# A change to a kernel

A Trainium2 kernel in Tile for eight cores. Each change is traced through the code before it is run; then its result is given, and at the end why.

## The inputs

From the reference program:

~~~python
kernel_name = 'mk_conv_attn_hybrid_d2_conv_nhwc256_r2_bd814d'
~~~

The reference program's inputs, by name, type and shape, before any split over the cores:

~~~text
x: bfloat16 [4, 32, 32, 128]
L0_conv_Wq: bfloat16 [128, 128]
L0_conv_Wk: bfloat16 [128, 128]
L0_conv_Wv: bfloat16 [128, 128]
L0_conv_w_lr: bfloat16 [128]
L0_conv_w_forget: bfloat16 [128]
L0_conv_w_eta: bfloat16 [128]
L0_conv_w1_0: bfloat16 [128, 256]
L0_conv_w2_0: bfloat16 [256, 128]
L0_conv_w1_1: bfloat16 [128, 256]
L0_conv_w2_1: bfloat16 [256, 128]
L1_attn_Wt: bfloat16 [128, 32]
L1_attn_Wx: bfloat16 [128, 32]
L1_attn_bh: bfloat16 [32]
L1_attn_Wa: bfloat16 [32, 1]
L1_attn_ba: bfloat16 [1]
L1_ffn_Wr: bfloat16 [128, 8]
L1_ffn_br: bfloat16 [8]
L1_ffn_ln_g: bfloat16 [8, 128]
L1_ffn_ln_b: bfloat16 [8, 128]
L1_ffn_W1: bfloat16 [8, 128, 512]
L1_ffn_b1: bfloat16 [8, 512]
L1_ffn_W2: bfloat16 [8, 512, 128]
L1_ffn_b2: bfloat16 [8, 128]
~~~

## The kernel

This version passes the check below. Parts that the changes do not touch are left out, as marked.

~~~python
import math
import ml_dtypes
import numpy as np
import concourse.bass as bass
from concourse import mybir
AF = mybir.ActivationFunctionType
ALU = mybir.AluOpType
AX = mybir.AxisListType
BF = mybir.dt.bfloat16
F32 = mybir.dt.float32
PSUM = bass.MemoryType.PSUM
GC1 = math.sqrt(2.0 / math.pi)
GA = 0.044715
NT = 32
NEG = -30000.0
def input_shard_spec():
    return {"x": (("core_a", "core_b"), None, None, None)}
def _consts():
    p = np.arange(128)
    g4 = (p[:, None] // 4 == p[None, :] // 4).astype(np.float32) / 4.0
    lg = np.zeros((128, 4, 128), np.float32)
    for g in range(4):
# ... lines 23 to 33 left out
    for t in range(128):
        for r in range(32):
# ... lines 36 to 38 left out
            if t + o >= 144:
                msk[1, t, r, 3] = NEG
    return cf, cb, msk.reshape(2, 128, 128)
def kernel(tc, ins, outs):
    nc = tc.nc
    pe, ve, ac, gp, sp = nc.tensor, nc.vector, nc.scalar, nc.gpsimd, nc.sync
# ... lines 45 to 52 left out
    def powr(out, in_, pre, e):
        n = in_.shape[0]
        if e not in ph_:
            ph_[e] = cst.tile([128, 8], F32, name="pw%d" % len(ph_))
            gp.memset(ph_[e][:], e)
        if pre is not None:
            ve.tensor_scalar(out, in_, pre[0], None, pre[1])
            in_ = out
        gp.tensor_tensor(out, in_, ph_[e][0:n, 0 : in_.shape[1]], ALU.pow)
    def mm(out, lhsT, rhs, start, stop, skip=False):
        return pe.matmul(out, lhsT, rhs, start=start, stop=stop, skip_group_check=skip)
    with tc.tile_pool(name="cst", bufs=1) as cst:
        eyef = cst.tile([128, 128], F32, name="eyef")
        eyeb = cst.tile([128, 128], BF, name="eyeb")
        band = cst.tile([128, 160], BF, name="band")
        g4 = cst.tile([128, 128], F32, name="g4")
        lg = cst.tile([128, 4, 128], F32, name="lg")
        ind = cst.tile([128, 8, 32], F32, name="ind")
        maskt = cst.tile([128, 32, 4], F32, name="maskt")
        xall = cst.tile([128, 8, 128], BF, name="xall")
        xv = xf.rearrange("(j p) c -> p j c", p=128)
        wkx = cst.tile([128, 131], BF, name="wkx")
        wq = cst.tile([128, 128], BF, name="wq")
        wv = cst.tile([128, 128], BF, name="wv")
        w10 = cst.tile([128, 256], BF, name="w10")
        a_w = cst.tile([128, 2, 128], BF, name="a_w")
        b_w = cst.tile([128, 256], BF, name="b_w")
        d_w = cst.tile([128, 2, 128], BF, name="d_w")
        glp = cst.tile([64, 32, 2, 32], BF, name="glp")
        sp.dma_start(out=xall[:, 0:4, :], in_=xv[:, 0:4, :])
        ac.dma_start(out=xall[:, 4:8, :], in_=xv[:, 4:8, :])
        gp.dma_start(out=eyeb[:], in_=cb_d[:, 0:128])
        sp.dma_start(out=g4[:], in_=cf_d[:, 0:128])
        ac.dma_start(out=wkx[:, 0:128], in_=ins["L0_conv_Wk"][:, :])
# ... lines 87 to 89 left out
        ac.dma_start(out=wv[:], in_=ins["L0_conv_Wv"][:, :])
# ... lines 91 to 94 left out
        sp.dma_start(out=d_w[:], in_=ins["L0_conv_w2_1"].rearrange("(c p) d -> p c d", p=128))
        gp.memset(glp[:], 0.0)
        xown = cst.tile([128, 4, 128], BF, name="xown")
        xwin = cst.tile([128, 5, 128], BF, name="xwin")
        wt4 = cst.tile([128, 32], BF, name="wt4")
        wx4 = cst.tile([128, 32], BF, name="wx4")
        bh4 = cst.tile([128, 1], BF, name="bh4")
        wabd = cst.tile([128, 4], BF, name="wabd")
        w1 = cst.tile([128, 8, 512], BF, name="w1")
        w2 = cst.tile([128, 8, 4, 128], BF, name="w2")
        wr_b = cst.tile([128, 8], BF, name="wr_b")
        br_b = cst.tile([1, 8], BF, name="br_b")
        lngb = cst.tile([8, 2, 128], BF, name="lngb")
        b1r = cst.tile([32, 128], BF, name="b1r")
        b2r = cst.tile([1, 8, 128], BF, name="b2r")
        onesr = cst.tile([1, 128], BF, name="onesr")
# ... lines 111 to 138 left out
        ktok = cst.tile([128, 8, 128], BF, name="ktok")
        kT = cst.tile([128, 1024], BF, name="kT")
        kaT = cst.tile([128, 32, 32], BF, name="kaT")
        nvT = cst.tile([128, 1024], BF, name="nvT")
        xnT = cst.tile([128, 1024], BF, name="xnT")
        gnsb = cst.tile([128, 2], F32, name="gnsb")
        coef = lambda n, w=32: cst.tile([128, w], F32, name=n)
        sT, omf, eta, bt, b2, rb, rb2, soe, ooe = (coef(n) for n in ("sT", "omf", "eta", "bt", "b2", "rb", "rb2", "soe", "ooe"))
        al, bpre = coef("al", 33), coef("bpre", 33)
        kbT = cst.tile([128, 1024], BF, name="kbT")
        kvbT = cst.tile([128, 1024], BF, name="kvbT")
        cc_ = cst.tile([128, 8, 32], F32, name="cc")
        c2 = cst.tile([128, 8, 32], F32, name="c2")
        fw = cst.tile([128, 4, 256], BF, name="fw")
        fws = cst.tile([128, 4, 256], BF, name="fws")
        w1g = cst.tile([128, 8, 512], BF, name="w1g")
        gT = cst.tile([128, 8], F32, name="gT")
        bT = cst.tile([128, 8], BF, name="bT")
        v32 = lambda t: t[:].rearrange("p (t i) -> p t i", i=32)
        bc = lambda c, a, n: c[:, a : a + n, None].to_broadcast([128, n, 32])
        with tc.tile_pool(name="su", bufs=1) as su, tc.tile_pool(name="sups", bufs=1, space=PSUM) as sups:
            st = su.tile([128, 2, 6], F32, name="st")
            pxt = []
            for h in range(2):
                p = sups.tile([128, 512], BF, name="pxt%d" % h)
# ... lines 164 to 167 left out
            mv = su.tile([128, 2], F32, name="mv")
            ve.bn_aggr(mv[:], st[:])
            m2 = su.tile([128, 1], F32, name="m2")
            ve.tensor_tensor(m2[:], mv[:, 0:1], mv[:, 0:1], ALU.mult)
            ve.tensor_tensor(mv[:, 1:2], mv[:, 1:2], m2[:], ALU.add)
            pg = sups.tile([128, 2], F32, name="pg", tag="ps", bufs=1)
            mm(pg[:], g4[:], mv[:], True, True)
            gm = su.tile([128, 2], F32, name="gm")
            ve.tensor_copy(gm[:], pg[:])
            gm2 = su.tile([128, 1], F32, name="gm2")
            ve.tensor_tensor(gm2[:], gm[:, 0:1], gm[:, 0:1], ALU.mult)
            gv = su.tile([128, 1], F32, name="gv")
# ... lines 180 to 184 left out
            th = su.tile([128, 8, 3], F32, name="th")
            ss = su.tile([128, 8], F32, name="ss")
            pw = sups.tile([128, 8, 3], F32, name="pw")
            pks = []
            for h in range(2):
                pk = sups.tile([128, 4, 128], F32, name="pk%d" % h)
# ... lines 191 to 197 left out
            sq = su.tile([128, 4, 128], F32, name="sq")
            ac.activation(sq[:], pks[0][:], AF.Square)
            ve.reduce_sum(ss[:, 0:4], sq[:], AX.X)
            sq1 = su.tile([128, 128], F32, name="sq1")
            for j in range(4):
                ac.activation(sq1[:], pks[1][:, j, :], AF.Square, accum_out=ss[:, 4 + j : 5 + j])
            ac.activation(th[:], pw[:], AF.Tanh, scale=0.5)
            rs = su.tile([128, 8], F32, name="rs")
            powr(rs[:], ss[:], (1e-24, ALU.max), -0.5)
            pco = sups.tile([128, 4, 24], F32, name="pco", tag="ps", bufs=1)
            for g in range(4):
                mm(pco[:, g, :], lg[:, g, :], th[:].rearrange("p j k -> p (j k)"), True, True)
            for h in range(2):
                ve.tensor_tensor(ktok[:, 4 * h : 4 * h + 4, :], pks[h][:], rs[:, 4 * h : 4 * h + 4, None].to_broadcast([128, 4, 128]), ALU.mult)
                pkt = sups.tile([128, 512], BF, name="pkt%d" % h, tag="pkt", bufs=1)
                for j in range(4):
                    pe.transpose(pkt[:, 128 * j : 128 * j + 128], ktok[:, 4 * h + j, :], eyeb[:])
                ac.activation(kT[:, 512 * h : 512 * h + 512], pkt[:], AF.Copy)
            pcv = pco[:].rearrange("p g (j k) -> p k j g", k=3)
            r32 = lambda t: t.rearrange("p (j g) -> p j g", g=4)
            ve.tensor_scalar(r32(eta[:]), pcv[:, 2], 0.5, 2e-5, ALU.add, ALU.max)
            ve.tensor_scalar(r32(omf[:]), pcv[:, 1], -1.0, 0.5, ALU.mult, ALU.add)
            ve.tensor_scalar(r32(sT[:]), pcv[:, 0], 0.5, -0.1 * 2.0 / 4096.0, ALU.add, ALU.mult)
            for h in range(2):
                pv = sups.tile([128, 512], F32, name="pv", tag="pv", bufs=1)
# ... lines 223 to 225 left out
            e0 = su.tile([128, 32], F32, name="e0")
            e1 = su.tile([128, 32], F32, name="e1")
            zer = su.tile([128, 32], F32, name="zer")
# ... lines 229 to 241 left out
            ret = su.tile([128, 32], F32, name="ret")
            ve.reciprocal(ret[:], eta[:])
            def scaled(eng, b):
                s8, c8 = slice(8 * b, 8 * b + 8), slice(256 * b, 256 * b + 256)
                return [
                    lambda: eng.tensor_tensor(kaT[:, s8, :], v32(kT)[:, s8, :], bc(al, 8 * b, 8), ALU.mult),
                    lambda: eng.tensor_tensor(v32(kbT)[:, s8, :], v32(kT)[:, s8, :], bc(rb, 8 * b, 8), ALU.mult),
                    lambda: eng.tensor_tensor(nvT[:, c8], nvT[:, c8], kT[:, c8], ALU.add),
                    lambda: eng.tensor_tensor(v32(kvbT)[:, s8, :], v32(nvT)[:, s8, :], bc(rb, 8 * b, 8), ALU.mult),
                ]
            for f in scaled(ve, 0)[0:2]:
                f()
            ve.tensor_tensor(b2[:], bt[:], bt[:], ALU.mult)
            ve.tensor_tensor(soe[:], sT[:], ret[:], ALU.mult)
            ve.tensor_tensor(ooe[:], omf[:], ret[:], ALU.mult)
            for f in scaled(ve, 0)[2:4]:
# ... lines 258 to 260 left out
            indb = cst.tile([128, 8, 32], F32, name="indb")
            eb = cst.tile([128, 8, 32], F32, name="eb")
            fb = cst.tile([128, 8, 32], F32, name="fb")
            mm_ = cst.tile([128, 8, 32], F32, name="mm_")
# ... lines 265 to 268 left out
            gp.tensor_tensor(indb[:], ind[:], bpre[:, None, 1:33].to_broadcast([128, 8, 32]), ALU.mult)
            ve.tensor_tensor_scan(f2(mm_), f2(eb), f2(indb), 0.0, ALU.mult, ALU.add)
            ve.tensor_tensor_scan(f2(cc_), f2(fb), f2(mm_), 0.0, ALU.mult, ALU.add)
            ve.tensor_tensor(f2(c2), f2(cc_), f2(indb), ALU.subtract)
        ET = mybir.EngineType
        with (
            tc.tile_pool(name="sc", bufs=1) as sc,
            tc.tile_pool(name="scps", bufs=1, space=PSUM) as scps,
            tc.manual_schedule(engines={ET.PE, ET.Activation, ET.DVE, ET.Pool}),
        ):
            gc = sc.tile([128, 8, 1024], BF, name="gc")
            hist = sc.tile([128, 8, 256], BF, name="hist")
            def tk(shape):
                return scps.tile(shape, F32, name="tk", tag="tk", bufs=3)
            def glp_piece(b):
                t0 = max(1, 8 * b)
                n = 8 * b + 8 - t0
                pgl = tk([64, 8, 32])
                for t in range(t0, t0 + n):
                    for c in range(2):
                        mm(pgl[32 * c : 32 * c + 32, t - t0, :], kT[:, 32 * t - 32 : 32 * t], kT[:, 32 * t : 32 * t + 32], True, True)
                def fin():
                    for c in range(2):
                        rw = slice(32 * c, 32 * c + 32)
                        ve.tensor_tensor(
                            glp[rw, t0 : t0 + n, c, :], pgl[rw, 0:n, :], bpre[rw, t0 : t0 + n, None].to_broadcast([32, n, 32]), ALU.mult
                        )
                return fin
            def gram_piece(j, a, n):
                pgc = tk([128, 8, 32])
                mm(pgc[:, 0:n, :].rearrange("p a b -> p (a b)"), kT[:, 128 * j : 128 * j + 128], kT[:, 32 * a : 32 * (a + n)], True, True)
                raw = sc.tile([128, 8, 32], F32, name="graw", tag="graw", bufs=2)
                ac.activation(raw[:, 0:n, :], pgc[:, 0:n, :], AF.Copy)
                gp.tensor_tensor(
                    gc[:, j, 32 * a : 32 * (a + n)].rearrange("p (a b) -> p a b", b=32),
                    raw[:, 0:n, :],
                    c2[:, j, a - 1 : a + n - 1, None].to_broadcast([128, n, 32]),
                    ALU.mult,
                )
            pieces = []
            for t0 in range(0, NT, 8):
                for j in range(8):
                    a = max(t0, 4 * j + 2)
                    if a < t0 + 8:
                        pieces.append((j, a, t0 + 8 - a))
            npiece = 0
            ks = sc.tile([128, 8, 128], BF, name="ks")
            ABT = sc.tile([128, 2, 256], BF, name="ABT0")
            DT = sc.tile([128, 256], BF, name="DT0")
            A, B, D = a_w[:], b_w[:], d_w[:]
            p0 = tk([128, 512])
            p1_ = tk([128, 256])
            for c in range(2):
                mm(p0[:, 128 * c : 128 * c + 128], A[:, c, :], eyeb[:], True, True)
                mm(p0[:, 256 + 128 * c : 384 + 128 * c], B[:, 128 * c : 128 * c + 128], eyeb[:], True, True)
                mm(p1_[:, 128 * c : 128 * c + 128], D[:, c, :], eyeb[:], True, True)
            ac.activation(ABT[:].rearrange("p a b -> p (a b)"), p0[:], AF.Copy)
            ac.activation(DT[:], p1_[:], AF.Copy)
            vA = scps.tile([128, 256], F32, name="vA")[:]
            vB = scps.tile([128, 256], F32, name="vB")[:]
            def newpa():
                return scps.tile([128, 64], F32, name="pa", tag="pa", bufs=1)
            def pa_prefetch(pa, t):
                nh = (t - 2) // 4 + 1 if t >= 2 else 0
                ops = []
                for c in range(2):
                    o = pa[:, 32 * c : 32 * c + 32]
                    ops.append((o, w10[:, 128 * c : 128 * c + 128], kaT[:, t, :], c == 0, t == 0 and c == 1, True))
                for j in range(nh):
                    rows = 32 * ((t - 2) % 4 + 1) if j == nh - 1 else 128
                    for c in range(2):
                        o = pa[:, 32 * c : 32 * c + 32]
                        ops.append((o, hist[0:rows, j, 128 * c : 128 * c + 128], gc[0:rows, j, 32 * t : 32 * t + 32], False, False, True))
                return [lambda a=a: mm(*a) for a in ops]
            def st_(shape, name, dt=BF, bufs=2):
                return sc.tile(shape, dt, name=name, tag=name, bufs=bufs)
            K3 = 1.0 / (3 * GA)
            KAP = 6.0 * GC1 * GA
            glp_piece(0)()
            npiece = 0
            pool_extra = [f for b in range(1, 4) for f in scaled(gp, b)]
            pa = newpa()
            for f in pa_prefetch(pa, 0):
                f()
            flat = lambda x: x if len(x.shape) == 2 else x.rearrange("p a b -> p (a b)")
            todo = lambda n: tail.pop(n)() if n in tail else None
            tail = {}
            U = {"A": flat(A), "B": B, "D": flat(D)}
            us = sc.tile([128, 256], F32, name="us", tag="us", bufs=2)
            ve.tensor_scalar(us[:], U["D"], ooe[:, 0:1], None, ALU.mult)
            vD = None
            for t in range(NT):
                tok = slice(32 * t, 32 * t + 32)
                last = t == NT - 1
                rs_ = (t + 1) % 8 == 0
                g0 = st_([128, 64], "g0")
                ac.activation(g0[:], pa[:], AF.Gelu_apprx_tanh)
                y0 = st_([128, 64], "y0", F32)
                ac.activation(y0[:], pa[:], AF.Square)
                todo("gram")
                fin = glp_piece((t + 4) // 8) if t % 8 == 4 and t < 24 else None
                p1 = scps.tile([128, 32], F32, name="ph", tag="ph", bufs=1)
                mm(p1[:], eyeb[:], kbT[:, tok], True, False)
                for c in range(2):
                    mm(p1[:], U["A"][:, 128 * c : 128 * c + 128], g0[:, 32 * c : 32 * c + 32], False, c == 1)
                h1 = st_([128, 32], "h1")
                ve.tensor_scalar(h1[:], p1[:], b2[:, t : t + 1], None, ALU.mult)
                z0 = st_([128, 64], "z0", F32)
                ve.scalar_tensor_tensor(z0[:], y0[:], 1.0 / GA, pa[:], ALU.add, ALU.mult)
                v0 = st_([128, 64], "v0", F32)
                ve.scalar_tensor_tensor(v0[:], y0[:], K3, g0[:], ALU.add, ALU.mult)
                q0 = st_([128, 64], "q0", F32)
                ve.tensor_scalar(q0[:], v0[:], -0.5 * KAP, 0.5, ALU.mult, ALU.add)
                if fin:
                    fin()
                t1 = tk([32, 256])
                for c in range(2):
                    mm(t1[:, 128 * c : 128 * c + 128], g0[:, 32 * c : 32 * c + 32], eyeb[:], True, True)
                todo("Atr")
                g0t = st_([32, 256], "g0t")
                ac.activation(g0t[:], t1[:], AF.Copy)
                t0 = st_([128, 64], "t0", F32)
                ac.activation(t0[:], z0[:], AF.Tanh, scale=GC1 * GA)
                pb = scps.tile([128, 64], F32, name="pc", tag="pc", bufs=1)
                for c in range(2):
                    mm(pb[:, 32 * c : 32 * c + 32], U["B"][:, 128 * c : 128 * c + 128], h1[:], True, True)
                g1 = st_([128, 64], "g1")
                ac.activation(g1[:], pb[:], AF.Gelu_apprx_tanh)
                y1 = st_([128, 64], "y1", F32)
                ac.activation(y1[:], pb[:], AF.Square)
                todo("Btr")
                todo("Dtr")
                todo("DTc")
                p2 = scps.tile([128, 32], F32, name="ph", tag="ph", bufs=1)
                mm(p2[:], eyeb[:], kvbT[:, tok], True, False)
                for c in range(2):
                    mm(p2[:], U["A"][:, 128 * c : 128 * c + 128], g0[:, 32 * c : 32 * c + 32], False, False)
                for c in range(2):
                    mm(p2[:], U["D"][:, 128 * c : 128 * c + 128], g1[:, 32 * c : 32 * c + 32], False, c == 1)
                v1 = st_([128, 64], "v1", F32)
                ve.scalar_tensor_tensor(v1[:], y1[:], K3, g1[:], ALU.add, ALU.mult)
                z1 = st_([128, 64], "z1", F32)
                ve.scalar_tensor_tensor(z1[:], y1[:], 1.0 / GA, pb[:], ALU.add, ALU.mult)
                t1_ = st_([128, 64], "t1_", F32)
                ac.activation(t1_[:], z1[:], AF.Tanh, scale=GC1 * GA)
                if "ABTc" in tail:
                    ABT = tail["ABTc"]()
                AT, BT = ABT[:, 0, :], ABT[:, 1, :]
                tg = tk([32, 512])
                for c in range(2):
                    mm(tg[:, 128 * c : 128 * c + 128], g1[:, 32 * c : 32 * c + 32], eyeb[:], True, True)
                mm(tg[:, 384:512], h1[:], eyeb[:], True, True)
                pre = []
                if not last:
                    npa = newpa()
                    pre = pa_prefetch(npa, t + 1)
                for f in pre[: min(6, max(2, len(pre) - 2))]:
                    f()
                dh2 = st_([128, 32], "dh2")
                ve.tensor_scalar(dh2[:], p2[:], soe[:, t : t + 1], None, ALU.mult)
                q1 = st_([128, 64], "q1", F32)
                ve.tensor_scalar(q1[:], v1[:], -0.5 * KAP, 0.5, ALU.mult, ALU.add)
                d0 = st_([128, 64], "d0")
                ve.scalar_tensor_tensor(d0[:], t0[:], -1.0, q0[:], ALU.add, ALU.mult)
                pd1 = scps.tile([128, 64], F32, name="pc", tag="pc", bufs=1)
                for c in range(2):
                    mm(pd1[:, 32 * c : 32 * c + 32], DT[:, 128 * c : 128 * c + 128], dh2[:], True, True)
                p3 = scps.tile([128, 32], F32, name="ph", tag="ph", bufs=1)
                mm(p3[:], eyeb[:], dh2[:], True, False)
                mm(tg[:, 256:384], dh2[:], eyeb[:], True, True)
                gdh = st_([32, 512], "gdh")
                ac.activation(gdh[:], tg[:], AF.Copy)
                pd = tk([64, 128])
                mm(pd[:], d0[:], eyeb[:], True, True)
                d0t = st_([64, 128], "d0t")
                ac.activation(d0t[:], pd[:], AF.Identity, bias=bt[0:64, t : t + 1], scale=bt[0:64, t : t + 1])
                late = 2 if len(pre) > 2 else 0
                for f in pre[6 : len(pre) - late]:
                    f()
                e1_ = st_([128, 64], "e1_", F32)
                ve.scalar_tensor_tensor(e1_[:], t1_[:], -1.0, q1[:], ALU.add, ALU.mult)
                da1 = st_([128, 64], "da1")
                ve.scalar_tensor_tensor(da1[:], e1_[:], 1.0, pd1[:], ALU.add, ALU.mult)
                for c in range(2):
                    mm(p3[:], BT[:, 128 * c : 128 * c + 128], da1[:, 32 * c : 32 * c + 32], False, c == 1)
                dh1 = st_([128, 32], "dh1")
                ve.tensor_copy(dh1[:], p3[:])
                th_ = tk([32, 256])
                for c in range(2):
                    mm(th_[:, 128 * c : 128 * c + 128], da1[:, 32 * c : 32 * c + 32], eyeb[:], True, True)
                hd = st_([32, 256], "hd")
                ac.activation(hd[:], th_[:], AF.Copy, scale=rb2[0:32, t : t + 1])
                pd0 = scps.tile([64, 128], F32, name="pc", tag="pc", bufs=1)
                for c in range(2):
                    mm(pd0[32 * c : 32 * c + 32, :], dh1[:], AT[:, 128 * c : 128 * c + 128], True, True)
                td = tk([32, 128])
                mm(td[:], dh1[:], eyeb[:], True, True)
                dh1t = st_([32, 128], "dh1t")
                ac.activation(dh1t[:], td[:], AF.Copy)
                da0 = st_([64, 128], "da0", BF, 4)
                ve.tensor_tensor(da0[:], pd0[:], d0t[:], ALU.mult)
                for o, i in loads[2 * t : 2 * t + 2] if t < NT - 1 else loads[2 * t :]:
                    sp.dma_start(out=o, in_=i)
                for c in range(2):
                    sp.dma_start(
                        out=hist[32 * (t % 4) : 32 * (t % 4) + 32, t // 4, 128 * c : 128 * c + 128],
                        in_=da0[32 * c : 32 * c + 32, :],
                    )
                new = {n: st_([128, 256], "w" + n) for n in "ABD"}
                def upd(v, name):
                    w = new[name]
                    ve.scalar_tensor_tensor(w[:], U[name], ooe[:, t : t + 1], v, ALU.mult, ALU.add)
                    if rs_:
                        ve.tensor_scalar(w[:], w[:], bpre[:, t + 1 : t + 2], None, ALU.mult)
                pgd = tk([128, 256])
                for c in range(2):
                    mm(pgd[:, 128 * c : 128 * c + 128], gdh[:, 128 * c : 128 * c + 128], gdh[:, 256:384], True, True)
                for f in pre[len(pre) - late :] if late else []:
                    f()
                for c in range(2):
                    mm(vA[:, 128 * c : 128 * c + 128], g0t[:, 128 * c : 128 * c + 128], dh1t[:], t == 0 and c == 0, False, True)
                upd(vA, "A")
                vds = st_([128, 256], "vds", F32)
                ac.activation(vds[:], pgd[:], AF.Copy)
                gp.tensor_tensor(new["D"][:], us[:], vds[:], ALU.add)
                if rs_:
                    gp.tensor_scalar(new["D"][:], new["D"][:], bpre[:, t + 1 : t + 2], 0.0, ALU.mult, ALU.add)
                if not last:
                    mm(npa[:], da0[:], glp[:, t + 1].rearrange("p a b -> p (a b)"), False, True, True)
                mm(vB, gdh[:, 384:512], hd[:], t == 0, False, True)
                upd(vB, "B")
                if rs_ and not last:
                    for v in (vA, vB):
                        ac.activation(v, v, AF.Copy, scale=bpre[:, t + 1 : t + 2])
                tail = {}
                if not last:
                    if vD is None:
                        nvD = vds
                    else:
                        nvD = st_([128, 256], "vD", F32)
                        gp.tensor_tensor(nvD[:], vD[:], vds[:], ALU.add)
                    if rs_:
                        sc_ = st_([128, 256], "vD", F32)
                        gp.tensor_scalar(sc_[:], nvD[:], bpre[:, t + 1 : t + 2], 0.0, ALU.mult, ALU.add)
                        nvD = sc_
                    vD = nvD
                    us = st_([128, 256], "us", F32)
                    gp.tensor_scalar(us[:], new["D"][:], ooe[:, t + 1 : t + 2], 0.0, ALU.mult, ALU.add)
                    gp.tensor_tensor(us[:], us[:], vD[:], ALU.add)
                    for f in pool_extra[0:1]:
                        f()
                    del pool_extra[0:1]
                    if t == 10:
                        gp.tensor_tensor(ks[:], ktok[:], cc_[:, :, 31:32].to_broadcast([128, 8, 128]), ALU.mult)
                    hold = {}
                    def tr(p, n, i, new=new):
                        for c in range(2):
                            mm(p[:, 256 * i + 128 * c : 256 * i + 128 * c + 128], new[n][:, 128 * c : 128 * c + 128], eyeb[:], True, True)
                    DT = st_([128, 256], "DT")
                    def Dtr(hold=hold, tr=tr):
                        hold["D"] = tk([128, 256])
                        tr(hold["D"], "D", 0)
                    def DTc(DT=DT, hold=hold, t=t, rs_=rs_):
                        if rs_:
                            ac.activation(DT[:], hold["D"][:], AF.Copy)
                        else:
                            ac.activation(DT[:], hold["D"][:], AF.Copy, scale=b2[:, t + 1 : t + 2])
                    def Atr(tr=tr, hold=hold):
                        hold["p"] = tk([128, 512])
                        tr(hold["p"], "A", 0)
                    def Btr(tr=tr, hold=hold):
                        tr(hold["p"], "B", 1)
                    ABn = st_([128, 2, 256], "ABT")
                    def ABTc(ABn=ABn, hold=hold):
                        ac.activation(ABn[:].rearrange("p a b -> p (a b)"), hold["p"][:], AF.Copy)
                        return ABn
                    tail = {"DTc": DTc, "Dtr": Dtr, "Atr": Atr, "Btr": Btr, "ABTc": ABTc}
                    if npiece < len(pieces):
                        tail["gram"] = lambda a=pieces[npiece]: gram_piece(*a)
                        npiece += 1
                    pa = npa
                U = new
            pf = tk([128, 256])
            for j in range(8):
                mm(pf[:], ks[:, j, :], hist[:, j, :], j == 0, j == 7)
            ve.tensor_copy(fw[:, 1, :], U["A"][:])
            gp.tensor_copy(fw[:, 3, :], U["D"][:])
            ac.activation(fw[:, 2, :], U["B"][:], AF.Copy)
            ve.scalar_tensor_tensor(fw[:, 0, :], w10[:], al[:, 32:33], pf[:], ALU.mult, ALU.add)
        rest(tc, nc, locals())
def rest(tc, nc, L):
    pe, ve, ac, gp, sp = nc.tensor, nc.vector, nc.scalar, nc.gpsimd, nc.sync
    powr = L["powr"]
    mm, ins, outs, cst = L["mm"], L["ins"], L["outs"], L["cst"]
    eyeb, eyef, fw, fws, gnsb = L["eyeb"], L["eyef"], L["fw"], L["fws"], L["gnsb"]
    xown, xwin, wq = L["xown"], L["xwin"], L["wq"]
    NW = 544
    with tc.tile_pool(name="r", bufs=1) as r, tc.tile_pool(name="rps", bufs=1, space=PSUM) as rps:
        big = lambda shape=(128, 512), dt=F32: rps.tile(list(shape), dt, name="big", tag="big", bufs=4)
        acc_ = lambda shape=(128, 512), dt=F32: rps.tile(list(shape), dt, name="acc_", tag="acc_", bufs=4)
        f3 = lambda t: t.rearrange("p a b -> p (a b)")
        mine = r.tile([128, 512], BF, name="mine")
        every = r.tile([128, 8, 512], BF, name="every")
# ... lines 572 to 577 left out
        xwT = r.tile([128, NW], BF, name="xwT")
        ac.activation(xwT[:], pxw[:, 0:NW], AF.Identity, bias=gnsb[:, 1:2], scale=gnsb[:, 0:1])
        qtok = r.tile([128, 5, 128], BF, name="qtok")
        qs = r.tile([128, 5], F32, name="qs")
        qr = r.tile([128, 5], F32, name="qr")
# ... lines 583 to 588 left out
        sq = r.tile([128, 4, 128], F32, name="sq2")
        sq4 = r.tile([32, 128], F32, name="sq4")
        ac.activation(sq[:], pq[:], AF.Square)
        ac.activation(sq4[:], pq4[:], AF.Square, accum_out=qs[0:32, 4:5])
        ve.reduce_sum(qs[:, 0:4], sq[:], AX.X)
        powr(qr[:], qs[:], (1e-24, ALU.max), -0.5)
        lngb, b1r, w1, w1g, gT, bT = L["lngb"], L["b1r"], L["w1"], L["w1g"], L["gT"], L["bT"]
        pgb = big([128, 2, 8], BF)
# ... lines 597 to 602 left out
        b1s = r.tile([128, 32], F32, name="b1s")
# ... lines 604 to 610 left out
        qT = r.tile([128, NW], BF, name="qT")
# ... lines 612 to 618 left out
        b1f = r.tile([128, 32], F32, name="b1f")
        ve.tensor_tensor(b1f[:], pbb[:], b1s[:], ALU.add)
        wrf = r.tile([128, 8], F32, name="wrf")
# ... lines 622 to 624 left out
        brs = r.tile([128, 8], F32, name="brs")
        ve.tensor_copy(brs[:], pbr[:])
        qp = r.tile([128, 192], BF, name="qp")
        gp.memset(qp[:], 0.0)
        mv = r.tile([128, 5, 2], F32, name="mv2")
        ve.memset(mv[:], 1.0)
        qeye = r.tile([128, 128], BF, name="qeye")
        ve.tensor_scalar(qeye[:], eyeb[:], 0.25, None, ALU.mult)
        with tc.collective(replica_groups=[list(range(8))], shared_outs=[every[:]], sems=1) as col:
            (recv,) = col.sems
            col.remote_dma_broadcast_einops(every[:], mine[:], remote_sem=recv, repeat="R p f -> S p R f")
            col.wait_inc(recv, 16, acquire=[every[:]])
        def mean(i, eng):
            pm = big([128, 256])
            for b in range(4):
                mm(pm[:], qeye[:], every[:, 2 * b + i // 2, 256 * (i % 2) : 256 * (i % 2) + 256], b == 0, b == 3)
            if eng is ac:
                ac.activation(fws[:, i, :], pm[:], AF.Copy)
            else:
                ve.tensor_copy(fws[:, i, :], pm[:])
            return fws[:, i, :]
        splits = [(0, 272), (272, 544)]
        def mlp_up(W, src, name):
            g = r.tile([128, 2, NW], BF, name=name)
            for a, b in splits:
                for c in range(2):
                    p = big([128, 272])
                    mm(p[:], W[:, 128 * c : 128 * c + 128], src[:, a:b], True, True)
                    ac.activation(g[:, c, a:b], p[:], AF.Gelu_apprx_tanh)
            return g
        W10 = mean(0, ac)
        A = mean(1, ve)
        g0 = mlp_up(W10, qT, "mg0")
        B = mean(2, ve)
        h1 = r.tile([128, NW], BF, name="mh1")
        for a, b in splits:
            p = big([128, 272])
            mm(p[:], eyeb[:], qT[:, a:b], True, False)
            for c in range(2):
                mm(p[:], A[:, 128 * c : 128 * c + 128], g0[:, c, a:b], False, c == 1)
            ve.tensor_copy(h1[:, a:b], p[:])
        D = mean(3, ve)
        g1 = mlp_up(B, h1, "mg1")
        dum = r.tile([1, 2], F32, name="dum")
        ac.activation(dum[0:1, 0:1], g1[0:1, 1, NW - 1 : NW], AF.Exp)
        pX = acc_([128, 4, 128])
        pX4 = acc_([32, 128])
        pO = [acc_([128, 2, 128]) for _ in range(2)]
        def tok_sum(dst, a, n, lhs_x, x_in, first, close):
            mm(dst, lhs_x, x_in, first, False, True)
            mm(dst, h1[:, a : a + n], eyeb[:], False, False, True)
            for c in range(2):
                mm(dst, g1[:, c, a : a + n], D[:, 128 * c : 128 * c + 128], False, close and c == 1, True)
        for w in range(5):
            n = wn[w]
            dst = pX[:, w, :] if w < 4 else pX4[:]
            tok_sum(dst, 128 * w, n, eyeb[0:n, 0:n], xwin[0:n, w, :], w in (0, 4), True)
        for g in range(4):
            tok_sum(pO[g // 2][:, g % 2, :], 16 + 128 * g, 128, eyeb[:], xown[:, g, :], g % 2 == 0, False)
        xlw = r.tile([128, 5, 128], BF, name="xlw")
        st = r.tile([128, 5, 6], F32, name="st2")
        rsd = r.tile([128, 5], F32, name="rsd")
        nmr = r.tile([128, 5], F32, name="nmr")
# ... lines 688 to 704 left out
        xlT = r.tile([128, NW], BF, name="xlT")
# ... lines 706 to 712 left out
        kk = r.tile([128, 160], BF, name="kk")
        ve.tensor_scalar(qp[:, 31:159], pqa[:], L["bh4"][:, 0:1], None, ALU.add)
        ac.activation(kk[:], pka[:], AF.Copy)
        R = 192
        H = r.tile([128, 32, R], BF, name="H")
        T = r.tile([128, 32, 128], BF, name="T")
        pe_ = big([128, 32, 4])
        def sub_ap(t, off, dims):
            a = t[:]
            return bass.AP(a.tensor, a.offset + off, [list(a.ap[0])] + dims)
        def hadd(eng, r0, n):
            dst = sub_ap(H, r0 * (R + 1), [[R + 1, n], [32, 5], [1, 32]])
            i0 = sub_ap(qp, r0, [[1, n], [32, 5], [1, 32]])
            i1 = sub_ap(kk, r0, [[1, n], [32, 5], [0, 32]])
            eng.tensor_tensor(dst, i0, i1, ALU.add)
# ... lines 728 to 732 left out
        em = r.tile([128, 32, 4], F32, name="em")
        ve.tensor_tensor(f3(em[:]), f3(pe_[:]), f3(L["maskt"][:]), ALU.add)
        mx = r.tile([128, 4], F32, name="mx")
        ve.reduce_max(mx[:], em[:].rearrange("p r g -> p g r"), AX.X)
        ve.tensor_tensor(em[:], em[:], mx[:, None, :].to_broadcast([128, 32, 4]), ALU.subtract)
        exs = r.tile([128, 32, 4], F32, name="exs")
        ac.activation(f3(exs[:]), f3(em[:]), AF.Exp)
        ac.activation(dum[0:1, 1:2], exs[0:1, 0, 0:1], AF.Gelu)
        sm = r.tile([128, 4], F32, name="sm")
        ve.reduce_sum(sm[:], exs[:].rearrange("p r g -> p g r"), AX.X)
        rsm = r.tile([128, 4], F32, name="rsm")
        ve.reciprocal(rsm[:], sm[:])
        aw = r.tile([128, 4, 32], BF, name="aw")
        ve.tensor_tensor(aw[:], exs[:].rearrange("p r g -> p g r"), rsm[:, :, None].to_broadcast([128, 4, 32]), ALU.mult)
        st3 = r.tile([128, 4, 6], F32, name="st3")
        mv3 = r.tile([128, 4, 2], F32, name="mv3")
        bandv = L["band"][:].rearrange("p (a b) -> p a b", b=32)
        for h in range(2):
            ad = r.tile([128, 2, 5, 32], BF, name="ad", tag="ad", bufs=2)
# ... lines 752 to 762 left out
            at = r.tile([128, 2, 2, 128], BF, name="at", tag="at", bufs=2)
            ac.activation(at[:, 0], pat[:, 0], AF.Copy)
            ve.tensor_copy(at[0:32, 1], pat[0:32, 1])
            for g in range(2):
                mm(pO[h][:, g, :], at[:, 0, g, :], xlw[:, 2 * h + g, :], False, False, True)
                mm(pO[h][:, g, :], at[0:32, 1, g, :], xlw[0:32, 2 * h + g + 1, :], False, True, True)
            for g in range(2):
                ve.bn_stats(st3[:, 2 * h + g, :], pO[h][:, g, :])
                ve.bn_aggr(mv3[:, 2 * h + g, :], st3[:, 2 * h + g, :])
        var = f3(mv3[:, :, 1:2])
        r12 = r.tile([128, 4], F32, name="r12")
        r1 = r.tile([128, 4], F32, name="r1")
        t12 = r.tile([128, 4], F32, name="t12")
        ir2 = r.tile([128, 4], F32, name="ir2")
# ... lines 777 to 780 left out
        xn = r.tile([128, 4, 128], F32, name="xn")
        x3 = r.tile([128, 4, 128], F32, name="x3")
        xnTb = r.tile([128, 512], BF, name="xnTb")
        xnTf = r.tile([128, 512], F32, name="xnTf")
        for h in range(2):
            pxn = big([128, 256])
            for g in range(2):
                G = 2 * h + g
# ... lines 789 to 797 left out
        omine = [r.tile([128, 2, 128], BF, name="omine%d" % i) for i in range(2)]
        we = r.tile([128, 4, 8], F32, name="we")
        def up(e):
            hs = []
            for c in range(4):
                p = big([128, 512])
                mm(p[:], w1g[:, e, 128 * c : 128 * c + 128], xnTb[:], True, True)
                h = r.tile([128, 512], BF, name="h", tag="h", bufs=8)
                ac.activation(h[:], p[:], AF.Gelu, bias=b1f[:, 4 * e + c : 4 * e + c + 1])
                hs.append(h)
            return hs
        def router():
            plg = acc_([128, 4, 8])
            for g in range(4):
                mm(plg[:, g, :], xnTf[:, 128 * g : 128 * g + 128], wrf[:], True, True)
            lo = r.tile([128, 4, 8], F32, name="lo")
            ve.tensor_tensor(lo[:], plg[:], ir2[:, :, None].to_broadcast([128, 4, 8]), ALU.mult)
            ve.tensor_tensor(lo[:], lo[:], brs[:, None, :].to_broadcast([128, 4, 8]), ALU.add)
            m8 = r.tile([128, 4, 8], F32, name="m8")
            for g in range(4):
                ve.max(m8[:, g, :], lo[:, g, :])
            mid = r.tile([128, 4], F32, name="mid")
            ve.tensor_tensor(mid[:], f3(m8[:, :, 0:1]), f3(m8[:, :, 1:2]), ALU.add)
            u = r.tile([128, 4, 8], F32, name="u")
            ve.scalar_tensor_tensor(u[:], mid[:, :, None].to_broadcast([128, 4, 8]), -0.5, lo[:], ALU.mult, ALU.add)
            ac.activation(f3(u[:]), f3(u[:]), AF.Tanh)
            sel = r.tile([128, 4, 8], F32, name="sel")
# ... lines 825 to 827 left out
        for e in range(8):
# ... lines 829 to 831 left out
            po = acc_([128, 4, 128])
            mm(po[:], L["onesr"][:], L["b2r"][0:1, e, None, :].to_broadcast([1, 4, 128]), True, False, True)
            for g in range(4):
                for c in range(4):
                    mm(po[:, g, :], hs[c][:, 128 * g : 128 * g + 128], w2[:, e, c, :], False, c == 3, True)
            nacc = r.tile([128, 4, 128], F32, name="acc", tag="acc", bufs=2)
            for g in range(4):
# ... lines 839 to 841 left out
        allo = [r.tile([128, 8, 256], BF, name="allo%d" % i) for i in range(2)]
# ... lines 843 to 852 left out
~~~

## The check

Each version is built for the chip and then run in the instruction-level simulator with its race detector on. The run must end, and the outputs must be finite and agree with the reference within bounds. A version can fail by a data race, a semaphore race, a deadlock, NaN or inf, wrong values, a read of memory that it has not written, or a refusal by the build. The simulator fills memory that was never written with NaN and refuses most reads of bytes that still belong to an earlier tile. Tile gives a tile its slot at its first write; tiles of one tag take their slots in the order in which the code first writes them, while other ready work may be reordered; a deadlock over slots is found when the kernel is built.

## Change 1, to the kernel above

~~~diff
--- before.py
+++ after.py
@@ -327,7 +327,7 @@
             vA = scps.tile([128, 256], F32, name="vA")[:]
             vB = scps.tile([128, 256], F32, name="vB")[:]
             def newpa():
-                return scps.tile([128, 64], F32, name="pa", tag="pa", bufs=1)
+                return scps.tile([128, 512], F32, name="pa", tag="pa", bufs=1)[:]
             def pa_prefetch(pa, t):
                 nh = (t - 2) // 4 + 1 if t >= 2 else 0
                 ops = []
@@ -340,6 +340,11 @@
                         o = pa[:, 32 * c : 32 * c + 32]
                         ops.append((o, hist[0:rows, j, 128 * c : 128 * c + 128], gc[0:rows, j, 32 * t : 32 * t + 32], False, False, True))
                 return [lambda a=a: mm(*a) for a in ops]
+            def fill(tile, n):
+                while n > 0:
+                    w = min(n, 384)
+                    mm(tile[:, 128 : 128 + w], eyeb[:], ktok[:, 0:3, :].rearrange("p a b -> p (a b)")[:, 0:w], True, True, True)
+                    n -= w
             def st_(shape, name, dt=BF, bufs=2):
                 return sc.tile(shape, dt, name=name, tag=name, bufs=bufs)
             K3 = 1.0 / (3 * GA)
@@ -353,6 +358,7 @@
             flat = lambda x: x if len(x.shape) == 2 else x.rearrange("p a b -> p (a b)")
             todo = lambda n: tail.pop(n)() if n in tail else None
             tail = {}
+            p1_ = scps.tile([128, 512], F32, name="ph", tag="ph", bufs=1)
             U = {"A": flat(A), "B": B, "D": flat(D)}
             us = sc.tile([128, 256], F32, name="us", tag="us", bufs=2)
             ve.tensor_scalar(us[:], U["D"], ooe[:, 0:1], None, ALU.mult)
@@ -362,19 +368,20 @@
                 last = t == NT - 1
                 rs_ = (t + 1) % 8 == 0
                 g0 = st_([128, 64], "g0")
-                ac.activation(g0[:], pa[:], AF.Gelu_apprx_tanh)
+                ac.activation(g0[:], pa[:, 0:64], AF.Gelu_apprx_tanh)
                 y0 = st_([128, 64], "y0", F32)
-                ac.activation(y0[:], pa[:], AF.Square)
+                ac.activation(y0[:], pa[:, 0:64], AF.Square)
                 todo("gram")
                 fin = glp_piece((t + 4) // 8) if t % 8 == 4 and t < 24 else None
-                p1 = scps.tile([128, 32], F32, name="ph", tag="ph", bufs=1)
-                mm(p1[:], eyeb[:], kbT[:, tok], True, False)
-                for c in range(2):
-                    mm(p1[:], U["A"][:, 128 * c : 128 * c + 128], g0[:, 32 * c : 32 * c + 32], False, c == 1)
+                p1 = p1_[:, 0:32]
+                fill(p1_, 320)
+                mm(p1, eyeb[:], kbT[:, tok], True, False)
+                for c in range(2):
+                    mm(p1, U["A"][:, 128 * c : 128 * c + 128], g0[:, 32 * c : 32 * c + 32], False, c == 1)
                 h1 = st_([128, 32], "h1")
-                ve.tensor_scalar(h1[:], p1[:], b2[:, t : t + 1], None, ALU.mult)
+                ve.tensor_scalar(h1[:], p1, b2[:, t : t + 1], None, ALU.mult)
                 z0 = st_([128, 64], "z0", F32)
-                ve.scalar_tensor_tensor(z0[:], y0[:], 1.0 / GA, pa[:], ALU.add, ALU.mult)
+                ve.scalar_tensor_tensor(z0[:], y0[:], 1.0 / GA, pa[:, 0:64], ALU.add, ALU.mult)
                 v0 = st_([128, 64], "v0", F32)
                 ve.scalar_tensor_tensor(v0[:], y0[:], K3, g0[:], ALU.add, ALU.mult)
                 q0 = st_([128, 64], "q0", F32)
@@ -389,26 +396,30 @@
                 ac.activation(g0t[:], t1[:], AF.Copy)
                 t0 = st_([128, 64], "t0", F32)
                 ac.activation(t0[:], z0[:], AF.Tanh, scale=GC1 * GA)
-                pb = scps.tile([128, 64], F32, name="pc", tag="pc", bufs=1)
+                pb_ = scps.tile([128, 512], F32, name="pc", tag="pc", bufs=1)
+                pb = pb_[:, 0:64]
+                fill(pb_, 256)
                 for c in range(2):
                     mm(pb[:, 32 * c : 32 * c + 32], U["B"][:, 128 * c : 128 * c + 128], h1[:], True, True)
                 g1 = st_([128, 64], "g1")
-                ac.activation(g1[:], pb[:], AF.Gelu_apprx_tanh)
+                ac.activation(g1[:], pb, AF.Gelu_apprx_tanh)
                 y1 = st_([128, 64], "y1", F32)
-                ac.activation(y1[:], pb[:], AF.Square)
+                ac.activation(y1[:], pb, AF.Square)
                 todo("Btr")
                 todo("Dtr")
                 todo("DTc")
-                p2 = scps.tile([128, 32], F32, name="ph", tag="ph", bufs=1)
-                mm(p2[:], eyeb[:], kvbT[:, tok], True, False)
-                for c in range(2):
-                    mm(p2[:], U["A"][:, 128 * c : 128 * c + 128], g0[:, 32 * c : 32 * c + 32], False, False)
-                for c in range(2):
-                    mm(p2[:], U["D"][:, 128 * c : 128 * c + 128], g1[:, 32 * c : 32 * c + 32], False, c == 1)
+                p2_ = scps.tile([128, 512], F32, name="ph", tag="ph", bufs=1)
+                p2 = p2_[:, 0:32]
+                fill(p2_, 256)
+                mm(p2, eyeb[:], kvbT[:, tok], True, False)
+                for c in range(2):
+                    mm(p2, U["A"][:, 128 * c : 128 * c + 128], g0[:, 32 * c : 32 * c + 32], False, False)
+                for c in range(2):
+                    mm(p2, U["D"][:, 128 * c : 128 * c + 128], g1[:, 32 * c : 32 * c + 32], False, c == 1)
                 v1 = st_([128, 64], "v1", F32)
                 ve.scalar_tensor_tensor(v1[:], y1[:], K3, g1[:], ALU.add, ALU.mult)
                 z1 = st_([128, 64], "z1", F32)
-                ve.scalar_tensor_tensor(z1[:], y1[:], 1.0 / GA, pb[:], ALU.add, ALU.mult)
+                ve.scalar_tensor_tensor(z1[:], y1[:], 1.0 / GA, pb, ALU.add, ALU.mult)
                 t1_ = st_([128, 64], "t1_", F32)
                 ac.activation(t1_[:], z1[:], AF.Tanh, scale=GC1 * GA)
                 if "ABTc" in tail:
@@ -425,16 +436,20 @@
                 for f in pre[: min(6, max(2, len(pre) - 2))]:
                     f()
                 dh2 = st_([128, 32], "dh2")
-                ve.tensor_scalar(dh2[:], p2[:], soe[:, t : t + 1], None, ALU.mult)
+                ve.tensor_scalar(dh2[:], p2, soe[:, t : t + 1], None, ALU.mult)
                 q1 = st_([128, 64], "q1", F32)
                 ve.tensor_scalar(q1[:], v1[:], -0.5 * KAP, 0.5, ALU.mult, ALU.add)
                 d0 = st_([128, 64], "d0")
                 ve.scalar_tensor_tensor(d0[:], t0[:], -1.0, q0[:], ALU.add, ALU.mult)
-                pd1 = scps.tile([128, 64], F32, name="pc", tag="pc", bufs=1)
+                pd1_ = scps.tile([128, 512], F32, name="pc", tag="pc", bufs=1)
+                pd1 = pd1_[:, 0:64]
+                fill(pd1_, 384 + 32 * max(0, 16 - len(pre)))
                 for c in range(2):
                     mm(pd1[:, 32 * c : 32 * c + 32], DT[:, 128 * c : 128 * c + 128], dh2[:], True, True)
-                p3 = scps.tile([128, 32], F32, name="ph", tag="ph", bufs=1)
-                mm(p3[:], eyeb[:], dh2[:], True, False)
+                p3_ = scps.tile([128, 512], F32, name="ph", tag="ph", bufs=1)
+                p3 = p3_[:, 0:32]
+                fill(p3_, 320)
+                mm(p3, eyeb[:], dh2[:], True, False)
                 mm(tg[:, 256:384], dh2[:], eyeb[:], True, True)
                 gdh = st_([32, 512], "gdh")
                 ac.activation(gdh[:], tg[:], AF.Copy)
@@ -448,11 +463,11 @@
                 e1_ = st_([128, 64], "e1_", F32)
                 ve.scalar_tensor_tensor(e1_[:], t1_[:], -1.0, q1[:], ALU.add, ALU.mult)
                 da1 = st_([128, 64], "da1")
-                ve.scalar_tensor_tensor(da1[:], e1_[:], 1.0, pd1[:], ALU.add, ALU.mult)
-                for c in range(2):
-                    mm(p3[:], BT[:, 128 * c : 128 * c + 128], da1[:, 32 * c : 32 * c + 32], False, c == 1)
+                ve.scalar_tensor_tensor(da1[:], e1_[:], 1.0, pd1, ALU.add, ALU.mult)
+                for c in range(2):
+                    mm(p3, BT[:, 128 * c : 128 * c + 128], da1[:, 32 * c : 32 * c + 32], False, c == 1)
                 dh1 = st_([128, 32], "dh1")
-                ve.tensor_copy(dh1[:], p3[:])
+                ve.tensor_copy(dh1[:], p3)
                 th_ = tk([32, 256])
                 for c in range(2):
                     mm(th_[:, 128 * c : 128 * c + 128], da1[:, 32 * c : 32 * c + 32], eyeb[:], True, True)
@@ -494,7 +509,9 @@
                 if rs_:
                     gp.tensor_scalar(new["D"][:], new["D"][:], bpre[:, t + 1 : t + 2], 0.0, ALU.mult, ALU.add)
                 if not last:
-                    mm(npa[:], da0[:], glp[:, t + 1].rearrange("p a b -> p (a b)"), False, True, True)
+                    p1_ = scps.tile([128, 512], F32, name="ph", tag="ph", bufs=1)
+                    fill(p1_, 256)
+                    mm(npa[:, 0:64], da0[:], glp[:, t + 1].rearrange("p a b -> p (a b)"), False, True, True)
                 mm(vB, gdh[:, 384:512], hd[:], t == 0, False, True)
                 upd(vB, "B")
                 if rs_ and not last:
~~~

### Trace

1. Hunks in order.
 - `newpa` now gives a [128, 512] F32 tile as an AP; tag "pa", bufs=1.
 - New `fill(tile, n)`: matmuls of `eyeb` by part of `ktok` into columns 128 and up of its tile.
 - `p1_` is created before the loop under tag "ph", [128, 512].
 - Readers of pa now use `pa[:, 0:64]`; p1 becomes `p1_[:, 0:32]` with `fill(p1_, 320)`.
 - pb becomes `pb_[:, 0:64]`, tag "pc", fill 256. p2 becomes `p2_[:, 0:32]`, tag "ph", fill 256.
 - pd1 becomes a view of `pd1_`, tag "pc", with a fill that depends on len(pre). p3 becomes a view of `p3_`, tag "ph", fill 320.
 - da1 and dh1 read the new views.
 - At the end of a trip that is not last, a new `p1_` is created and filled with 256, before the npa matmul, which now writes `npa[:, 0:64]`.

2. Does PSUM still hold everything? 512 F32 is 2048 bytes, exactly one bank, and a PSUM tile was padded to a bank before. The tags are tk 3, vA 1, vB 1, pa 1, ph 1, pc 1, which is 8 banks of 8. The count is unchanged. `sups` closes before `scps` opens. Closed by the sum.

3. Are the columns of `fill` in bounds? `w = min(n, 384)`, so the output is at most 128:512. The source `ktok[:, 0:3, :]` flattens to 384 contiguous columns, cut to w.
 - At t=0, `pa_prefetch(npa, 1)` has nh=0, so len(pre)=2 and n = 384 + 32·14 = 832: widths 384, 384, 64.
 - At t=15, the prefetch for t=16 has nh = 14//4+1 = 4, so len(pre)=10 and n=576: widths 384, 192.
 - At t=31, pre is empty and n=896: widths 384, 384, 128.
 The loop ends each time, as n falls by w. Each moving operand is at most 512 columns, within one bank.

4. Are the operands legal and written? `eyeb` and `ktok` are both BF in SBUF, 128 partitions; the output is F32 in PSUM. `eyeb` was loaded by a DMA and already feeds transposes. `ktok` is written in full by `ve.tensor_tensor(ktok[:, 4 * h : 4 * h + 4, :], ...)` for h=0 and 1, before the "sc" pool, and lives in cst. It is read later by `ks` only, so no new write meets the fill's read.

5. Does a fill's start=True wipe a partial sum? The Trainium skill, on PSUM, says that a first matmul clears the written-bits of the whole 2 KiB bank on the quadrants it writes. So any fill inside an open group would lose that group. The orders are:
 - p1: `fill(p1_, 320)`, then `mm(p1, eyeb[:], kbT[:, tok], True, False)`, then two matmuls with U["A"]. No fill falls between.
 - p2: fill, then start, then four accumulating matmuls. Between them no fill is traced.
 - p3: `fill(p3_, 320)`, then start, then tg, pd, prefetch; the BT matmuls close it. The only fills in the neighbourhood are pd1_'s, which come before and lie in another bank.
 - pb and pd1: the fill precedes, and each half is start and stop, so nothing accumulates.
 - The end fill of p1_ comes before the next trip's own start.
 vA, vB and pa are never given to `fill`. The long accumulations in vA and vB and the open pa group, held across the end fill, sit in their own banks. Closed by `mm(p1, ..., True, False)` standing after the fill, and likewise for the rest.

6. Does pa still accumulate? The first prefetch matmul has start for c == 0 and clears the bank; c=1 without start finds clear bits and overwrites its 32 columns. The closing matmul writes 64 columns, `npa[:, 0:64]`, from da0 [64, 128] and glp flattened to 64. The tile grew, the region used did not; columns 64:512 are neither written nor read. All three readers are cut to 0:64. `pa = npa` carries the AP on; `pa[:, 32 * c : ...]` slices it as vA's AP is sliced.

7. Could a fill write a bank while Vector or Scalar reads it? Such a collision needs PE on the bank of a live reader. Within one tile, every fill precedes the matmuls whose result is read. PE writes land in issue order, by the Trainium skill's PSUM page, so the reader waiting on the last matmul also follows the fills. Across tiles of one tag with bufs=1, the first write needs the earlier tile's release, which depends on all of its accessors. Thus p2_'s fill waits for h1, p3_'s for dh2, p1_'s end fill for dh1, pd1_'s for g1, y1 and z1, pb_'s for da0. Fills from one row tile, K=128 throughout, do not meet the rule on different row tiles.

8. Is there a slot cycle now that first writes moved earlier on PE? The four engines keep code order here.
 - End fill of p1_ at t=0: needs dh1, whose result the PE already awaited for pd0 and td earlier in its queue. No cycle.
 - `fill(pb_, 256)` at t=1: needs da0 of t=0. On Vector da0 stands before upd(vA), and its inputs pd0 and d0t come from earlier PE work.
 - `fill(p2_, 256)`: needs h1, already awaited by the pb matmuls.
 - `fill(pd1_, ...)`: needs z1 and g1, y1. z1 stands before dh2 on Vector and needs only pb and y1. Scalar reaches y1 before DTc.
 - `fill(p3_, 320)`: needs dh2, which reads p2, closed earlier on PE.
 The first-write order on "ph" is p1_, p2_, p3_, p1_ of the next trip, as created. The last trip makes no p1_, so none is left unwritten. The p1_ made before the loop is first written at t=0 by fill 320.

9. Does the name `p1_` clash? The setup's `p1_ = tk([128, 256])` was read by the DT copy before the rebinding, and the printed closures do not capture it. In trip t, p1 views p1_ from the previous end; h1 reads it before the rebinding near the trip's end. `fill` uses `mm` from the enclosing scope, and `n` is its own. `t0` and `t1` are not involved.

10. Were all old uses converted? h1, z0, g1, y1, z1, dh2, da1 and dh1 use the AP without `[:]`. An unconverted `[:]` on the cut views p1, pb, p2, pd1 and p3 would also be harmless.

11. Can the fills bring NaN? They write finite products into columns 128:512 that nobody reads; readers take 0:32 or 0:64, all of which the real matmuls write. The added matmuls look made to keep the PE busy.

12. Weighing: no fault appears in bounds, bits, slots or ordering. The riskiest access is the end-of-trip `fill(p1_, 256)`, which claims "ph" early; `ve.tensor_copy(dh1[:], p3)`, already needed by earlier PE work, closes it. For the written-bits, the start flag on each real first matmul closes it. The lines left out do not bear on this. The forecast is that the version passes.

Verdict before the run: it passes the check (chance of passing: 92 in 100).

### Result

The version passed the check.

## Why change 1 passed

A near version read memory that it had not written, or went out of bounds:

~~~text
concourse.bass_interp.WorkerFailure: Worker process crashed during simulation: 1 (exit code 1), 2 (exit code 1), 3 (exit code 1), 4 (exit code 1), 5 (exit code 1), 6 (exit code 1), 7 (exit code 1), 8 (exit code 1)
Worker 1 raised RuntimeError: Attempt to read data for psum tensor pc_388 (id: 20) accessed memory that's potentially conflicting with
- pv_275 (line 222, id: 11)
(The other workers' errors are in this exception's `raised`, and on stderr.)
~~~

From that version to this one (the hunks that bear on the fault; one other is left out):

~~~diff
--- before.py
+++ after.py
@@ -344,5 +344,5 @@
                 while n > 0:
                     w = min(n, 384)
-                    mm(tile[:, 128 : 128 + w], eyeb[:], ktok[:, 0:3, :].rearrange("p a b -> p (a b)")[:, 0:w], False, False, True)
+                    mm(tile[:, 128 : 128 + w], eyeb[:], ktok[:, 0:3, :].rearrange("p a b -> p (a b)")[:, 0:w], True, True, True)
                     n -= w
             def st_(shape, name, dt=BF, bufs=2):
@@ -373,8 +374,7 @@
                 todo("gram")
                 fin = glp_piece((t + 4) // 8) if t % 8 == 4 and t < 24 else None
-                p1_ = scps.tile([128, 512], F32, name="ph", tag="ph", bufs=1)
                 p1 = p1_[:, 0:32]
+                fill(p1_, 320)
                 mm(p1, eyeb[:], kbT[:, tok], True, False)
-                fill(p1_, 320)
                 for c in range(2):
                     mm(p1, U["A"][:, 128 * c : 128 * c + 128], g0[:, 32 * c : 32 * c + 32], False, c == 1)
@@ -411,8 +411,8 @@
                 p2_ = scps.tile([128, 512], F32, name="ph", tag="ph", bufs=1)
                 p2 = p2_[:, 0:32]
+                fill(p2_, 256)
                 mm(p2, eyeb[:], kvbT[:, tok], True, False)
                 for c in range(2):
                     mm(p2, U["A"][:, 128 * c : 128 * c + 128], g0[:, 32 * c : 32 * c + 32], False, False)
-                fill(p2_, 256)
                 for c in range(2):
                     mm(p2, U["D"][:, 128 * c : 128 * c + 128], g1[:, 32 * c : 32 * c + 32], False, c == 1)
@@ -449,4 +449,5 @@
                 p3_ = scps.tile([128, 512], F32, name="ph", tag="ph", bufs=1)
                 p3 = p3_[:, 0:32]
+                fill(p3_, 320)
                 mm(p3, eyeb[:], dh2[:], True, False)
                 mm(tg[:, 256:384], dh2[:], eyeb[:], True, True)
@@ -464,5 +465,4 @@
                 da1 = st_([128, 64], "da1")
                 ve.scalar_tensor_tensor(da1[:], e1_[:], 1.0, pd1, ALU.add, ALU.mult)
-                fill(p3_, 320)
                 for c in range(2):
                     mm(p3, BT[:, 128 * c : 128 * c + 128], da1[:, 32 * c : 32 * c + 32], False, c == 1)
@@ -510,5 +510,6 @@
                     gp.tensor_scalar(new["D"][:], new["D"][:], bpre[:, t + 1 : t + 2], 0.0, ALU.mult, ALU.add)
                 if not last:
-                    fill(npa, 256)
+                    p1_ = scps.tile([128, 512], F32, name="ph", tag="ph", bufs=1)
+                    fill(p1_, 256)
                     mm(npa[:, 0:64], da0[:], glp[:, t + 1].rearrange("p a b -> p (a b)"), False, True, True)
                 mm(vB, gdh[:, 384:512], hd[:], t == 0, False, True)
~~~

The easiest place to break is the first matmul into a bank taken over from the closed `sups` pool. `fill` now passes `True, True, True`, so each fill starts its own group and overwrites columns 128 and up. The PSUM page supplies the rule: a matmul without the start flag adds wherever the written-bit is set.

The near version passed `False, False, True`. Its message names `pc_388` against `pv_275`. The pair is the trip-0 `fill(pb_, 256)`, the first writer of tag "pc", and the set-up tile `pv`. With no start earlier in that bank by a `pc` tile, the fill accumulated onto columns still holding `pv` data. In the near version `fill(p1_, 320)` followed `mm(p1, ..., True, False)`, which had already cleared its bank's bits; that fits "pc" being reported rather than "ph".

A starting fill clears the bits of the whole 2 KiB bank, so it may not fall inside an open group. Hence the fills of `p1_`, `p2_` and `p3_` now stand ahead of each group's first matmul. The end-of-trip fill moved from `npa`, whose sum is still open, to a new `p1_`. Left in its old place, such a fill would likely have cost the partial sum (not run). How the near version behaves on a chip was not run.

The trace in hindsight. The forecast was right. Step 5 decided it: each starting fill precedes its group's own start, and `vA`, `vB` and the open pa group are in other banks. The recounts hold: 8 banks, and pd1 fills of 832, 576 and 896 columns at trips 0, 15 and 31. The gap is that step 5 asked only what a start wipes; no step asked what a first write without one would read from the earlier pool's tile, which is the near version's failure. The pass settles, when the kernel is built, the slot-order doubt of step 8 and, in the simulator, the NaN doubt of step 11. No step leaned on left-out lines.

To carry over. When dummy matmuls are added to PSUM tiles, check that each either starts its own group or follows a start by the same tile in that bank, and that no starting one falls inside a group still accumulating there.
